# A change to a kernel

A Trainium2 kernel in Tile for eight cores. Each change is traced through the code before it is run; then its result is given, and at the end why.

## The inputs

From the reference program:

~~~python
kernel_name = 'mk_xattn_ffn_d1_seqx_r2_837a37'
~~~

The reference program's inputs, by name, type and shape, before any split over the cores:

~~~text
x: bfloat16 [4, 1024, 1024]
ctx_1024: bfloat16 [4, 1024, 512]
L0_xattn_in_proj_w: bfloat16 [1024, 512]
L0_xattn_conv_w: bfloat16 [1024, 4]
L0_xattn_conv_b: bfloat16 [1024]
L0_xattn_x_proj_w: bfloat16 [64, 1024]
L0_xattn_dt_proj_w: bfloat16 [1024, 32]
L0_xattn_dt_proj_b: bfloat16 [1024]
L0_xattn_A_log: bfloat16 [1024, 16]
L0_xattn_D: bfloat16 [1024]
L0_ffn_switch_w: bfloat16 [8, 1048576]
L0_ffn_switch_b: bfloat16 [8]
L0_ffn_w1: bfloat16 [8, 64, 64]
L0_ffn_b1: bfloat16 [8, 64]
L0_ffn_w2: bfloat16 [8, 64, 64]
L0_ffn_b2: bfloat16 [8, 64]
L0_ffn_w3: bfloat16 [1024, 1024]
L0_ffn_b3: bfloat16 [1024]
~~~

## The kernel

This version passes the check below. Lines that stand in the diff are not repeated here, as marked.

~~~python
# ... lines 1 to 4 stand in the diff
dt = mybir.dt
AF = mybir.ActivationFunctionType
ALU = mybir.AluOpType
AX = mybir.AxisListType
G = [list(range(8))]
M8 = ("core_a", "core_b", "hbm")
# ... lines 11 to 30 stand in the diff
    es = ExitStack()
# ... lines 32 to 102 stand in the diff
                nc.vector.bn_stats(st[:, i, :], v)
            mv = work.tile([128, 2], f32, name="mv" + tag)
            nc.vector.bn_aggr(mv[:], st[:].rearrange("p a b -> p (a b)"))
            r = work.tile([128, 3], f32, name="r" + tag)
            nc.vector.tensor_scalar(r[:, 0:1], mv[:, 1:2], 1e-5, None, ALU.add)
# ... lines 108 to 193 stand in the diff
        b3r = const.tile([1, 1024], bf, name="b3r")
        ones1 = const.tile([1, 128], bf, name="ones1")
# ... lines 196 to 203 stand in the diff
            nc.vector.memset(onesf[:], 1.0)
            nc.sync.dma_start(b3r[:], ins["L0_ffn_b3"].unsqueeze(0))
# ... lines 206 to 257 stand in the diff
                nc.tensor.matmul(lg[32 * g:32 * g + 32, 0:256], xn[:, i * 32:(i + 1) * 32], sw[:, :, i * 32:(i + 1) * 32],
                                 start=(i < 4), stop=(i >= 28), tile_position=(0, 32 * g))
            lm = work.tile([128, 8, 32], f32, name="lm")
# ... lines 261 to 273 stand in the diff
            nc.vector.tensor_reduce(lo[:], pl[:, 0:64].rearrange("p (r e) -> p e r", r=8), AX.X, ALU.add)
            nc.vector.tensor_tensor(lo[:], lo[:], swb[:], ALU.add)
            mx = work.tile([128, 8], f32, name="mx")
            nc.vector.max(mx[:], lo[:])
            ix = work.tile([128, 8], dt.uint32, name="ix")
            nc.vector.max_index(ix[:], mx[:], lo[:])
            ng = work.tile([128, 1], f32, name="ng")
            nc.vector.tensor_scalar(ng[:], mx[:, 0:1], -1.0, None, ALU.mult)
            pe = work.tile([128, 8], f32, name="pe")
            se = work.tile([128, 1], f32, name="se")
            nc.scalar.activation(pe[:], mx[:], AF.Exp, bias=ng[:], accum_out=se[:])
            nc.vector.reciprocal(se[:], se[:])
            gt = work.tile([128, 2], f32, name="gt")
            nc.vector.tensor_scalar(gt[:], pe[:, 0:2], se[:], None, ALU.mult)
            pidx = [nc.tensor.value_load(ix[0:1, k:k + 1], min_val=0, max_val=7) for k in range(2)]
            aidx = [nc.scalar.value_load(ix[0:1, k:k + 1], min_val=0, max_val=7) for k in range(2)]
            W2g = work.tile([128, 2, 128], bf, name="W2g")
            b2s = work.tile([128, 2], f32, name="b2s")
            for k in range(2):
# ... lines 293 to 312 stand in the diff
                nc.tensor.matmul(p[:], ones1[:], b3r[:, h * 512:(h + 1) * 512], start=False, stop=False)
# ... lines 314 to 332 stand in the diff
~~~

## The check

Each version is built for the chip and then run in the instruction-level simulator with its race detector on. The run must end, and the outputs must be finite and agree with the reference within bounds. A version can fail by a data race, a semaphore race, a deadlock, NaN or inf, wrong values, a read of memory that it has not written, or a refusal by the build. The simulator fills memory that was never written with NaN and refuses most reads of bytes that still belong to an earlier tile. Tile gives a tile its slot at its first write; tiles of one tag take their slots in the order in which the code first writes them, while other ready work may be reordered; a deadlock over slots is found when the kernel is built.

## Change 1, to the kernel above

~~~diff
--- before.py
+++ after.py
@@ -1,4 +1,3 @@
-import numpy as np
 from concourse import mybir
 import concourse.bass as bass
 from concourse.masks import make_identity
@@ -11,20 +10,13 @@
 def input_shard_spec():
     return {
         "x": (None, M8, None),
-        "L0_xattn_in_proj_w": (M8, None),
-        "L0_xattn_conv_w": (M8, None),
-        "L0_xattn_conv_b": (M8,),
-        "L0_xattn_x_proj_w": (None, M8),
-        "L0_xattn_dt_proj_w": (M8, None),
-        "L0_xattn_dt_proj_b": (M8,),
-        "L0_xattn_A_log": (M8, None),
-        "L0_xattn_D": (M8,),
+        "L0_xattn_A_log": (None, M8),
         "L0_ffn_switch_w": (None, M8),
     }
 def kernel(tc, ins, outs):
     nc = tc.nc
     bf, f32 = dt.bfloat16, dt.float32
-    NB, L, NS = 4, 1024, 16
+    NB = 4
     out = outs[0]
     ins = {k: v[tuple(slice(None) for _ in v.shape)] for k, v in ins.items()}
     from contextlib import ExitStack
@@ -32,71 +24,118 @@
     with es:
         P = lambda name, bufs, **k: es.enter_context(tc.tile_pool(name=name, bufs=bufs, **k))
         const = P("const", 1)
+        one = P("one", 1)
         work = P("work", 2)
-        scan = P("scan", 3)
-        one = P("one", 1)
-        bcp = P("bcp", 3)
-        psp = P("psp", 6, space=bass.MemoryType.PSUM)
-        psy = P("psy", 2, space=bass.MemoryType.PSUM)
+        ddp = P("ddp", 3)
+        gatp = P("gatp", 4)
+        yrp = P("yrp", 2)
+        dap = P("dap", 3)
+        prp = P("prp", 2)
+        gen = P("gen", 2, space=bass.MemoryType.PSUM)
+        dbp = P("dbp", 2, space=bass.MemoryType.PSUM)
+        ysp = P("ysp", 1, space=bass.MemoryType.PSUM)
         dram = P("dram", 1, space=bass.MemoryType.DRAM)
-        def ps(n=512, d=f32):
-            return psp.tile([128, n], d, name="ps", tag="ps")
-        cnt = [0]
-        def exchange(dst, src, **kw):
-            with tc.collective(replica_groups=G, shared_outs=[dst], sems=1) as cc:
-                (recv,) = cc.sems
-                inc = cc.remote_dma_broadcast_einops(dst, src, remote_sem=recv, **kw)
-                cc.wait_inc(recv, inc, acquire=[dst])
+        es.enter_context(tc.manual_schedule(engines={mybir.EngineType.Pool}))
+        def ps(d=f32):
+            return gen.tile([128, 512 if d == f32 else 1024], d, name="ps", tag="ps")
+        flip = [0]
+        def ps0(d=f32):
+            flip[0] += 1
+            if flip[0] % 2:
+                return ps(d)
+            t = dbp.tile([128, 1024], f32, name="db", tag="db")
+            if d == f32:
+                return t[:, 0:512]
+            return t[:].bitcast(bf)[:, 0:1024]
+        ev = [0]
+        def evac(o, i):
+            ev[0] += 1
+            if ev[0] % 2:
+                nc.scalar.copy(o, i)
+            else:
+                nc.vector.tensor_copy(o, i)
+        pid_s = nc.sync.partition_id()
+        pid_t = nc.tensor.partition_id()
+        bigA = one.tile([128, 8192], bf, name="bigA", tag="bigA")
+        ipT = bigA[:, 0:4096].rearrange("p (k e) -> p k e", k=4)
+        cdiag = bigA[:, 4096:8192].rearrange("p (e j c) -> p e j c", e=8, j=4)
+        ipn_t = yrp.tile([128, 4096], bf, name="yr", tag="yr")
+        ipn = ipn_t[:].rearrange("p (e d) -> p e d", e=8)
+        ipv = ins["L0_xattn_in_proj_w"].rearrange("(e p) d -> p e d", p=128)
+        def load_ctx(bs):
+            nb = len(bs)
+            t = one.tile([128, 8192], bf, name="bigB", tag="bigB")
+            cN = t[:, 0:1536].rearrange("p (b d) -> p b d", b=3)[:, 0:nb, :]
+            cH = t[:, 1536:3072].rearrange("p (b d) -> p b d", b=3)[:, 0:nb, :]
+            cT = t[:, 3072:3072 + 4 * nb * 131].rearrange("p (k b l) -> p k b l", k=4, b=nb)
+            xin = t[:, 4644:4644 + 8 * nb * 131].rearrange("p (e b l) -> p e b l", e=8, b=nb)
+            for i, b in enumerate(bs):
+                nc.sync.dma_start(cN[:, i, :], ins["ctx_1024"][b, bass.ds(pid_s * 128, 128), :])
+            for i, b in enumerate(bs):
+                nc.sync.dma_start(cH[0:3, i, :], ins["ctx_1024"][b, bass.ds((pid_s * 128 + 1021) % 1024, 3), :])
+            return cN, cH, cT, xin
+        for q in range(4):
+            nc.scalar.dma_start(ipn[:, 2 * q:2 * q + 2, :], ipv[:, 2 * q:2 * q + 2, :])
+        ctx0 = load_ctx([0])
         ident = const.tile([128, 128], bf, name="ident")
         make_identity(nc, ident[:])
-        ctxN0 = None
-        def load_ctx(b):
-            t = one.tile([128, 8, 512], bf, name="ctxN")
-            v = ins["ctx_1024"][b].rearrange("(t p) d -> p t d", p=128)
-            for q in range(4):
-                nc.sync.dma_start(t[:, 2 * q:2 * q + 2, :], v[:, 2 * q:2 * q + 2, :])
-            return t
-        ipw = const.tile([128, 512], bf, name="ipw")
-        nc.scalar.dma_start(ipw[:], ins["L0_xattn_in_proj_w"][:, :])
-        ctx0 = load_ctx(0)
-        small = const.tile([128, 4 + 32 + 16], bf, name="small")
-        nc.scalar.dma_start(small[:, 0:4], ins["L0_xattn_conv_w"][:, :])
-        nc.scalar.dma_start(small[:, 4:36], ins["L0_xattn_dt_proj_w"][:, :])
-        nc.scalar.dma_start(small[:, 36:52], ins["L0_xattn_A_log"][:, :])
-        vec = const.tile([128, 3], bf, name="vec")
-        nc.scalar.dma_start(vec[:, 0:1], ins["L0_xattn_conv_b"].unsqueeze(1))
-        nc.scalar.dma_start(vec[:, 1:2], ins["L0_xattn_dt_proj_b"].unsqueeze(1))
-        nc.scalar.dma_start(vec[:, 2:3], ins["L0_xattn_D"].unsqueeze(1))
-        xpw = const.tile([64, 128], bf, name="xpw")
-        nc.scalar.dma_start(xpw[:], ins["L0_xattn_x_proj_w"][:, :])
+        sml = const.tile([128, 8, 4 + 32 + 2 + 2], bf, name="sml")
+        nc.scalar.dma_start(sml[:, :, 0:4], ins["L0_xattn_conv_w"].rearrange("(e p) j -> p e j", p=128))
+        nc.scalar.dma_start(sml[:, :, 4:36], ins["L0_xattn_dt_proj_w"].rearrange("(e p) j -> p e j", p=128))
+        nc.scalar.dma_start(sml[:, :, 36:38], ins["L0_xattn_A_log"].rearrange("(e p) j -> p e j", p=128))
+        row8 = const.tile([16, 128], bf, name="row8")
+        nc.scalar.dma_start(row8[0:8, :], ins["L0_xattn_conv_b"].rearrange("(e p) -> e p", p=128))
+        nc.scalar.dma_start(row8[8:16, :], ins["L0_xattn_D"].rearrange("(e p) -> e p", p=128))
+        xpn_t = one.tile([128, 1024], bf, name="w3n", tag="w3n")
+        xpn = xpn_t[0:64, :]
+        nc.sync.dma_start(xpn, ins["L0_xattn_x_proj_w"][:, :])
+        dtT = const.tile([33, 1024], bf, name="dtT")
+        nc.sync.dma_start(dtT[32:33, :], ins["L0_xattn_dt_proj_b"].unsqueeze(0))
         xt = const.tile([128, 4, 1024], bf, name="xt")
         for b in range(NB):
             nc.scalar.dma_start(xt[:, b, :], ins["x"][b])
-        smf = const.tile([128, 4 + 3], f32, name="smf")
-        nc.vector.tensor_copy(smf[:, 0:4], small[:, 0:4])
-        nc.vector.tensor_copy(smf[:, 4:7], vec[:])
-        convb, dtb, Dv = smf[:, 4:5], smf[:, 5:6], smf[:, 6:7]
-        Aneg = const.tile([128, 16], f32, name="Aneg")
-        nc.scalar.activation(Aneg[:], small[:, 36:52], AF.Exp)
+        selt = const.tile([3, 8, 3], bf, name="selt")
+        nc.vector.memset(selt[:], 0.0)
+        nc.vector.tensor_copy(selt[:, 1:8, :], ident[0:3, 0:3].unsqueeze(1).broadcast_to([3, 7, 3]))
+        sel2 = const.tile([2, 2, 128], bf, name="sel2")
+        nc.vector.tensor_copy(sel2[:], ident[0:2, 0:2].unsqueeze(2).broadcast_to([2, 2, 128]))
+        smf = const.tile([128, 8, 6], f32, name="smf")
+        nc.vector.tensor_copy(smf[:, :, 0:4], sml[:, :, 0:4])
+        p = ps0(bf)
+        nc.tensor.transpose(p[:, 0:16], row8[:], ident[0:16, 0:16])
+        nc.vector.tensor_copy(smf[:, :, 4:6], p[:, 0:16].rearrange("p (j e) -> p e j", j=2))
+        Aneg = const.tile([128, 8, 2], f32, name="Aneg")
+        nc.scalar.activation(Aneg[:], sml[:, :, 36:38], AF.Exp)
         nc.vector.tensor_scalar(Aneg[:], Aneg[:], -1.0, None, ALU.mult)
-        cdiag = const.tile([128, 5, 128], bf, name="cdiag")
-        for j in range(4):
-            nc.vector.tensor_scalar(cdiag[:, j, :], ident[:], smf[:, j:j + 1], None, ALU.mult)
-        nc.vector.tensor_scalar(cdiag[:, 4, :], ident[:], Dv, None, ALU.mult)
-        p = ps(1024, bf)
-        ipT = const.tile([128, 4, 128], bf, name="ipT")
         for k in range(4):
-            nc.tensor.transpose(p[:, k * 128:(k + 1) * 128], ipw[:, k * 128:(k + 1) * 128], ident[:])
-        nc.vector.tensor_copy(ipT[:].rearrange("p a b -> p (a b)"), p[:, 0:512])
-        p = ps(1024, bf)
-        nc.tensor.transpose(p[:, 0:64], xpw[:], ident[0:64, 0:64])
-        nc.tensor.transpose(p[0:32, 128:256], small[:, 4:36], ident[:])
-        xpT = const.tile([128, 64], bf, name="xpT")
-        nc.vector.tensor_copy(xpT[:], p[:, 0:64])
-        dtT = const.tile([32, 128], bf, name="dtT")
-        nc.vector.tensor_copy(dtT[:], p[0:32, 128:256])
-        mhalf = const.tile([128, 4], f32, name="mhalf")
+            p = ps0(bf)
+            for e in range(8):
+                nc.tensor.transpose(p[:, e * 128:(e + 1) * 128], ipn[:, e, k * 128:(k + 1) * 128], ident[:])
+            evac(ipT[:, k, :], p[:, 0:1024])
+        for e in range(8):
+            for j in range(4):
+                if j < 3:
+                    nc.vector.tensor_scalar(cdiag[:, e, j, :], ident[:], smf[:, e, j:j + 1], None, ALU.mult)
+                else:
+                    nc.gpsimd.tensor_scalar(cdiag[:, e, j, :], ident[:], smf[:, e, j:j + 1], 1.0, ALU.mult, ALU.mult)
+        p = ps0(bf)
+        xpT = const.tile([128, 8, 64], bf, name="xpT")
+        for e in range(8):
+            nc.tensor.transpose(p[:, e * 64:(e + 1) * 64], xpn[:, e * 128:(e + 1) * 128], ident[0:64, 0:64])
+        evac(xpT[:].rearrange("p a b -> p (a b)"), p[:, 0:512])
+        p = ps0(bf)
+        for e in range(8):
+            nc.tensor.transpose(p[0:32, e * 128:(e + 1) * 128], sml[:, e, 4:36], ident[:])
+        evac(dtT[0:32, :], p[0:32, 0:1024])
+        diagD = const.tile([128, 8, 128], bf, name="diagD")
+        for e in range(8):
+            nc.gpsimd.tensor_scalar(diagD[:, e, :], ident[:], smf[:, e, 5:6], 1.0, ALU.mult, ALU.mult)
+        mhalf = const.tile([128, 1], f32, name="mhalf")
         nc.vector.memset(mhalf[:], -0.5)
+        u = const.tile([128, 8, 4, 128], bf, name="u")
+        dd = [None] * NB
+        gat = {}
+        diagB, Cb, BTf, crec = {}, {}, {}, {}
         def ln_stats(views, tag):
             st = work.tile([128, 2, 6], f32, name="st" + tag)
             for i, v in enumerate(views):
@@ -108,86 +147,141 @@
             nc.gpsimd.tensor_tensor(r[:, 1:2], r[:, 0:1], mhalf[:, 0:1], ALU.pow)
             nc.vector.scalar_tensor_tensor(r[:, 2:3], mv[:, 0:1], -1.0, r[:, 1:2], ALU.mult, ALU.mult)
             return r[:, 1:2], r[:, 2:3]
-        sz = const.tile([128, 4, 1024], bf, name="sz")
-        def make_sz(b):
-            rs, nm = ln_stats([xt[:, b, 0:512], xt[:, b, 512:1024]], "z")
-            nc.scalar.activation(sz[:, b, :], xt[:, b, :], AF.Silu, bias=nm, scale=rs)
-        bcd = [dram.tile([32, 1024], bf, name=f"bcd{b}") for b in range(NB)]
-        def prep(b, ctxN):
-            ctxT = one.tile([128, 4, 1024], bf, name="ctxT")
+        def prep(bs, bufs4, pp, chunk):
+            cN, cH, cT, xin = bufs4
+            nb = len(bs)
+            b0 = bs[0]
+            W = nb * 128
             for k in range(4):
-                p = ps(1024, bf)
-                for t in range(8):
-                    nc.tensor.transpose(p[:, t * 128:(t + 1) * 128], ctxN[:, t, k * 128:(k + 1) * 128], ident[:])
-                if k % 2 == 0:
-                    nc.scalar.copy(ctxT[:, k, :], p[:])
+                p = pp()
+                pv = p[:, 0:nb * 131].rearrange("p (b l) -> p b l", b=nb)
+                for i in range(nb):
+                    nc.tensor.matmul(pv[:, i, 3:131], cN[:, i, k * 128:(k + 1) * 128], ident[:], start=True, stop=True)
+                    nc.tensor.matmul(pv[:, i, 0:3], cH[0:3, i, k * 128:(k + 1) * 128],
+                                     selt[:].rearrange("p a b -> p (a b)")[:, bass.ds(pid_t * 3, 3)], start=True, stop=True)
+                evac(cT[:, k, :, :], pv)
+            yield
+            uv = u[:, :, b0:b0 + nb, :]
+            for e in range(8):
+                p = pp()
+                pv = p[:, 0:nb * 131]
+                for k in range(4):
+                    nc.tensor.matmul(pv, ipT[:, k, e * 128:(e + 1) * 128], cT[:, k, :, :].rearrange("p b l -> p (b l)"), start=(k == 0), stop=(k == 3))
+                evac(xin[:, e, :, :].rearrange("p b l -> p (b l)"), pv)
+                if e % chunk == chunk - 1:
+                    yield
+            for e in range(8):
+                p = pp()
+                pv = p[:, 0:W].rearrange("p (b l) -> p b l", b=nb)
+                for j in range(4):
+                    nc.tensor.matmul(pv, cdiag[:, e, j, :], xin[:, e, :, j:j + 128], start=(j == 0), stop=(j == 3))
+                nc.scalar.activation(uv[:, e, :, :], pv, AF.Silu, bias=smf[:, e, 4:5])
+                if e % chunk == chunk - 1 and e < 7:
+                    yield
+            p = pp()
+            for e in range(8):
+                nc.tensor.matmul(p[0:64, 0:W].rearrange("p (b l) -> p b l", b=nb), xpT[:, e, :], uv[:, e, :, :], start=(e == 0), stop=(e == 7))
+            xdt = one.tile([33, W], bf, name="xdt", tag="xdt%d" % nb)
+            xdc = one.tile([64, nb, 128], bf, name="xdc", tag="xdc%d" % nb)
+            nc.scalar.copy(xdt[0:32, :], p[0:32, 0:W])
+            nc.vector.memset(xdt[32:33, :], 1.0)
+            nc.vector.tensor_copy(xdc[32:64, :, :].rearrange("p b l -> p (b l)"), p[32:64, 0:W])
+            p = pp()
+            for i in range(nb):
+                for e in range(8):
+                    nc.tensor.matmul(p[:, i * 32:i * 32 + 16], uv[:, e, i, :], xpT[:, e, 32:48], start=(e == 0), stop=(e == 7))
+            BTs = one.tile([128, nb, 16], bf, name="BTs", tag="BTs%d" % nb)
+            nc.vector.tensor_copy(BTs[:], p[:, 0:nb * 32].rearrange("p (b n) -> p b n", n=32)[:, :, 0:16])
+            yield
+            BTr = one.tile([128, nb, 8, 2], bf, name="BTr", tag="BTr%d" % nb)
+            cr = one.tile([2, nb, 8, 128], bf, name="crec") if nb == 1 else dram.tile([2, nb, 8, 128], bf, name="crecd")
+            yield "want"
+            with tc.collective(replica_groups=G, shared_outs=[BTr[:], cr[:]], sems=2) as cc:
+                yield "in"
+                s0, s1 = cc.sems
+                i0 = cc.remote_dma_broadcast_einops(BTr[:], BTs[:], remote_sem=s0, rearrange="R p b (S j) -> S p b R j")
+                i1 = cc.remote_dma_broadcast_einops(cr[:], xdc[48:64, :, :], remote_sem=s1, rearrange="R (S j) b f -> S j b R f")
+                cc.wait_inc(s0, i0, acquire=[BTr[:]])
+                cc.wait_inc(s1, i1, acquire=[cr[:]])
+            BF = one.tile([128, nb, 8, 2], f32, name="BTf", tag="BTf%d" % nb)
+            for i, b in enumerate(bs):
+                dd[b] = ddp.tile([128, 8, 2, 128], bf, name="dd", tag="dd")
+                crec[b] = cr[:, i, :, :]
+                BTf[b] = BF[:, i, :, :]
+            eg = 4 if nb == 1 else 1
+            du = one.tile([128, 8, 3, 128], bf, name="du", tag="du")
+            for e0 in range(0, 8, eg):
+                p = pp()
+                for e in range(e0, e0 + eg):
+                    nc.tensor.matmul(p[:, (e - e0) * W:(e - e0 + 1) * W], dtT[:, e * 128:(e + 1) * 128], xdt[:, :], start=True, stop=True)
+                if nb == 1:
+                    nc.scalar.activation(dd[b0][:, e0:e0 + 4, 0, :], p[:, 0:512].rearrange("p (e l) -> p e l", e=4), AF.Softplus)
                 else:
-                    nc.scalar.copy(ctxT[:, k, :], p[:])
-            xin = work.tile([128, 1028], bf, name="xin")
-            nc.vector.memset(xin[:, 0:4], 0.0)
-            for h in range(2):
-                p = ps()
-                for k in range(4):
-                    nc.tensor.matmul(p[:], ipT[:, k, :], ctxT[:, k, h * 512:(h + 1) * 512], start=(k == 0), stop=(k == 3))
-                nc.scalar.copy(xin[:, 4 + h * 512:4 + (h + 1) * 512], p[:])
-            u = work.tile([128, 1024], bf, name="u")
-            xd_part = one.tile([64, 1024], bf, name="xdp")
-            for h in range(2):
-                p = ps()
-                for j in range(4):
-                    nc.tensor.matmul(p[:], cdiag[:, j, :], xin[:, 1 + j + h * 512:1 + j + h * 512 + 512], start=(j == 0), stop=(j == 3))
-                nc.scalar.activation(u[:, h * 512:(h + 1) * 512], p[:], AF.Silu, bias=convb)
-            for h in range(2):
-                p = ps()
-                nc.tensor.matmul(p[0:64, :], xpT[:], u[:, h * 512:(h + 1) * 512], start=True, stop=True)
-                nc.scalar.copy(xd_part[:, h * 512:(h + 1) * 512], p[0:64, :])
-            rec = one.tile([64, 8, 128], bf, name="xrec")
-            exchange(rec[:], xd_part[:].rearrange("p (s f) -> p s f", s=8), rearrange="R p S f -> S p R f")
-            p = ps()
+                    dl = work.tile([128, 3, 128], bf, name="dl")
+                    nc.scalar.activation(dl[:], p[:, 0:W].rearrange("p (b l) -> p b l", b=3), AF.Softplus)
+                    nc.vector.tensor_tensor(du[:, e0, :, :], dl[:], uv[:, e0, :, :], ALU.mult)
+                    for i, b in enumerate(bs):
+                        nc.gpsimd.tensor_copy(dd[b][:, e0, 0, :], dl[:, i, :])
+                    if e0 % chunk == chunk - 1:
+                        yield
+            for i, b in enumerate(bs):
+                for hh in range(2):
+                    sl = slice(4 * hh, 4 * hh + 4)
+                    if nb == 1:
+                        nc.vector.tensor_tensor(du[:, sl, 0, :], dd[b][:, sl, 0, :], uv[:, sl, 0, :], ALU.mult)
+                    p = ps(bf) if nb > 1 else ps0(bf)
+                    for e in range(4 * hh, 4 * hh + 4):
+                        nc.tensor.transpose(p[:, e * 128:(e + 1) * 128], du[:, e, i, :], ident[:])
+                    nc.scalar.copy(dd[b][:, sl, 1, :], p[:, hh * 512:hh * 512 + 512].rearrange("p (e l) -> p e l", e=4))
+                yield
+            nc.vector.tensor_copy(BF[:], BTr[:])
+        def bc_setup(b):
+            diagB[b] = work.tile([128, 2, 8, 128], bf, name="diagB")
             for r in range(8):
-                nc.tensor.matmul(p[0:64, 0:128], ident[0:64, 0:64], rec[:, r, :], start=(r == 0), stop=(r == 7))
-            xs = work.tile([64, 128], bf, name="xs")
-            nc.scalar.copy(xs[:], p[0:64, 0:128])
-            xd = work.tile([64, 8, 128], bf, name="xd")
-            exchange(xd[:], xs[:], repeat="R p f -> S p R f")
-            xdf = xd[:].rearrange("p s f -> p (s f)")
-            nc.sync.dma_start(bcd[b][:], xdf[32:64, :])
-            delta = work.tile([128, 1024], bf, name="delta")
-            for h in range(2):
-                p = ps()
-                nc.tensor.matmul(p[:], dtT[:], xdf[0:32, h * 512:(h + 1) * 512], start=True, stop=True)
-                nc.scalar.activation(delta[:, h * 512:(h + 1) * 512], p[:], AF.Softplus, bias=dtb)
-            du = work.tile([128, 1024], bf, name="du")
-            nc.vector.tensor_tensor(du[:], delta[:], u[:], ALU.mult)
-            return u, delta, du
-        def scan_stage(b, u, delta, du):
-            py = [psy.tile([128, 512], f32, name=f"py{h}", tag="py") for h in range(2)]
-            for h in range(2):
-                nc.tensor.matmul(py[h][:], cdiag[:, 4, :], u[:, h * 512:(h + 1) * 512], start=True, stop=False)
-            for n in range(NS):
-                if n % 2 == 0:
-                    Bb = bcp.tile([128, 2, 1024], bf, name="Bb")
-                    nc.sync.dma_start(Bb[:], bcd[b][n:n + 2, :].unsqueeze(0).broadcast_to([128, 2, 1024]))
-                    Cb = bcp.tile([128, 2, 1024], bf, name="Cb")
-                    nc.sync.dma_start(Cb[:], bcd[b][16 + n:16 + n + 2, :].unsqueeze(0).broadcast_to([128, 2, 1024]))
-                dA = scan.tile([128, 1024], f32, name="dA")
-                nc.scalar.activation(dA[:], delta[:], AF.Exp, scale=Aneg[:, n:n + 1])
-                db = scan.tile([128, 1024], bf, name="db")
-                nc.vector.tensor_tensor(db[:], du[:], Bb[:, n % 2, :], ALU.mult)
-                hh = scan.tile([128, 1024], bf, name="hh")
-                nc.vector.tensor_tensor_scan(hh[:], dA[:], db[:], 0.0, ALU.mult, ALU.add)
-                pr = scan.tile([128, 1024], bf, name="pr")
-                nc.gpsimd.tensor_tensor(pr[:], hh[:], Cb[:, n % 2, :], ALU.mult)
+                for n in range(2):
+                    nc.scalar.activation(diagB[b][:, n, r, :], ident[:], AF.Copy, scale=BTf[b][:, r, n:n + 1])
+            Cb[b] = work.tile([128, 2, 1024], bf, name="Cb")
+            if b > 0:
+                nc.sync.dma_start(Cb[b][:], crec[b].rearrange("j r f -> j (r f)").unsqueeze(0).broadcast_to([128, 2, 1024]))
+                return
+            for n in range(2):
                 for h in range(2):
-                    nc.tensor.matmul(py[h][:], ident[:], pr[:, h * 512:(h + 1) * 512], start=False, stop=(n == NS - 1))
-            yg = one.tile([128, 1024], bf, name="yg")
-            for h in range(2):
-                nc.vector.tensor_tensor(yg[:, h * 512:(h + 1) * 512], py[h][:], sz[:, b, h * 512:(h + 1) * 512], ALU.mult)
-            yr = work.tile([128, 8, 128], bf, name="yr")
-            exchange(yr[:], yg[:].rearrange("p (s f) -> p s f", s=8), rearrange="R p S f -> S p R f")
-            return yr
-        sw = const.tile([128, 8, 1024], bf, name="sw")
-        w3T = const.tile([128, 8, 1024], bf, name="w3T")
+                    p = ps()
+                    nc.tensor.matmul(p[:], sel2[:, n, :], crec[b].rearrange("p r f -> p (r f)")[:, h * 512:(h + 1) * 512], start=True, stop=True)
+                    nc.scalar.copy(Cb[b][:, n, h * 512:(h + 1) * 512], p[:])
+        def gather(b, gs):
+            for g in gs:
+                gat[b, g] = gatp.tile([128, 8, 2, 2, 128], bf, name="gat", tag="gat")
+            with tc.collective(replica_groups=G, shared_outs=[gat[b, g][:] for g in gs], sems=len(gs)) as cc:
+                yield
+                for s, g in zip(cc.sems, gs):
+                    dst = gat[b, g][:].rearrange("p r a t l -> p r (a t l)")
+                    inc = cc.remote_dma_broadcast_einops(dst, dd[b][:, 2 * g:2 * g + 2, :, :].rearrange("p a t l -> p (a t l)"),
+                                                         remote_sem=s, repeat="R p f -> S p R f")
+                    cc.wait_inc(s, inc, acquire=[gat[b, g][:]])
+        szT = const.tile([128, 4, 1024], bf, name="szT")
+        def make_sz():
+            szn = yrp.tile([128, 4096], bf, name="yr", tag="yr")
+            for b in range(NB):
+                rs, nm = ln_stats([xt[:, b, 0:512], xt[:, b, 512:1024]], "z")
+                nc.scalar.activation(szn[:, b * 1024:(b + 1) * 1024], xt[:, b, :], AF.Silu, bias=nm, scale=rs)
+            yield
+            szr = yrp.tile([128, 4096], bf, name="yr", tag="yr")
+            yield "want"
+            with tc.collective(replica_groups=G, shared_outs=[szr[:]], sems=1) as cc:
+                yield "in"
+                (s,) = cc.sems
+                inc = cc.remote_dma_broadcast_einops(szr[:].rearrange("p (b r f) -> p b r f", b=4, r=8),
+                                                     szn[:].rearrange("p (b s f) -> p b s f", b=4, s=8),
+                                                     remote_sem=s, rearrange="R p b S f -> S p b R f")
+                cc.wait_inc(s, inc, acquire=[szr[:]])
+            yield
+            for b in range(NB):
+                p = ps(bf)
+                for r in range(8):
+                    nc.tensor.transpose(p[:, r * 128:(r + 1) * 128], szr[:, b * 1024 + r * 128:b * 1024 + (r + 1) * 128], ident[:])
+                nc.scalar.copy(szT[:, b, :], p[:])
+                yield
         W1 = const.tile([128, 8 * 128], bf, name="W1")
         W2 = const.tile([128, 8 * 128], bf, name="W2")
         b12 = const.tile([128, 2, 8], f32, name="b12")
@@ -196,8 +290,14 @@
         onesf = const.tile([128, 128], f32, name="onesf")
         swb = const.tile([128, 8], f32, name="swb")
         mask = const.tile([128, 8, 32], bf, name="mask")
+        ffn = {}
         def setup_ffn():
+            sw_t = one.tile([128, 8192], bf, name="bigA", tag="bigA")
+            sw = sw_t[:].rearrange("p (e d) -> p e d", e=8)
             swv = ins["L0_ffn_switch_w"].rearrange("e (l d) -> l e d", d=1024)
+            w3_t = one.tile([128, 8192], bf, name="bigB", tag="bigB")
+            w3T = w3_t[:].rearrange("p (k f) -> p k f", k=8)
+            ffn["sw"], ffn["w3T"] = sw, w3T
             for e in range(8):
                 nc.sync.dma_start(sw[:, e, :], swv[:, e, :])
             nc.vector.memset(ones1[:], 1.0)
@@ -206,52 +306,70 @@
             swb16 = work.tile([128, 8], bf, name="swb16")
             nc.sync.dma_start(swb16[:], ins["L0_ffn_switch_b"].unsqueeze(0).broadcast_to([128, 8]))
             nc.vector.tensor_copy(swb[:], swb16[:])
-            for e in range(8):
-                for g in range(4):
-                    pass
-            nc.vector.tensor_copy(
-                mask[:],
-                ident[:].rearrange("p (g d) -> p g d", g=4)[:, 0:1, :].broadcast_to([128, 8, 32]))
+            idv = ident[:].rearrange("p (g d) -> p g d", g=4)
+            nc.vector.tensor_copy(mask[:], idv[:, 0:1, :].broadcast_to([128, 8, 32]))
             for g in range(1, 4):
-                nc.vector.tensor_tensor(
-                    mask[:], mask[:],
-                    ident[:].rearrange("p (g d) -> p g d", g=4)[:, g:g + 1, :].broadcast_to([128, 8, 32]), ALU.add)
+                nc.vector.tensor_tensor(mask[:], mask[:], idv[:, g:g + 1, :].broadcast_to([128, 8, 32]), ALU.add)
+            yield
             for wi, (wname, Wt, bname) in enumerate((("L0_ffn_w1", W1, "L0_ffn_b1"), ("L0_ffn_w2", W2, "L0_ffn_b2"))):
-                nat = one.tile([128, 8, 128], bf, name="wnat")
+                nat_t = one.tile([128, 1024], bf, name="w3n", tag="w3n")
+                nat = nat_t[:].rearrange("p (e f) -> p e f", e=8)
                 nc.vector.memset(nat[:], 0.0)
                 v = ins[wname].rearrange("e a b -> a e b")
                 nc.sync.dma_start(nat[0:64, :, 0:64], v)
                 nc.sync.dma_start(nat[64:128, :, 64:128], v)
-                p = ps(1024, bf)
+                p = ps(bf)
                 for e in range(8):
                     nc.tensor.transpose(p[:, e * 128:(e + 1) * 128], nat[:, e, :], ident[:])
                 nc.scalar.copy(Wt[:], p[:])
                 bn = one.tile([8, 128], bf, name="bnat")
                 nc.sync.dma_start(bn[:, 0:64], ins[bname][:, :])
                 nc.sync.dma_start(bn[:, 64:128], ins[bname][:, :])
-                p = ps(1024, bf)
+                p = ps(bf)
                 nc.tensor.transpose(p[:, 0:8], bn[:], ident[0:8, 0:8])
                 nc.vector.tensor_copy(b12[:, wi, :], p[:, 0:8])
+                yield
             for j in range(8):
-                w3n = work.tile([128, 1024], bf, name="w3n")
+                w3n = one.tile([128, 1024], bf, name="w3n", tag="w3n")
                 nc.sync.dma_start(w3n[:], ins["L0_ffn_w3"][j * 128:(j + 1) * 128, :])
-                p = ps(1024, bf)
+                p = ps(bf)
                 for k in range(8):
                     nc.tensor.transpose(p[:, k * 128:(k + 1) * 128], w3n[:, k * 128:(k + 1) * 128], ident[:])
                 nc.scalar.copy(w3T[:, :, j * 128:(j + 1) * 128], p[:].rearrange("p (k f) -> p k f", k=8))
-        def token_stage(b, yr):
+                yield
+        ysum, yrec = {}, {}
+        def y_start(b):
+            ysum[b] = ysp.tile([128, 1024], f32, name="ys")
+            for e in range(8):
+                nc.tensor.matmul(ysum[b][:, e * 128:(e + 1) * 128], u[:, e, b, :], diagD[:, e, :], start=(e % 4 == 0), stop=False)
+        def y_add(b, g):
+            yr = yrec[b, g]
+            for a in range(2):
+                e = 2 * g + a
+                for r in range(8):
+                    for n in range(2):
+                        nc.tensor.matmul(ysum[b][:, e * 128:(e + 1) * 128], yr[:, r, 2 * a + n, :], ident[:], start=False,
+                                         stop=(e % 4 == 3 and r == 7 and n == 1))
+        tk = {}
+        od = [dram.tile([8, 128, 1024], bf, name=f"od{b}") for b in range(NB)]
+        def token_a(b):
+            yg = one.tile([128, 1024], bf, name="tt", tag="tt")
+            for h in range(2):
+                sl = slice(h * 512, (h + 1) * 512)
+                nc.vector.tensor_tensor(yg[:, sl], ysum[b][:, sl], szT[:, b, sl], ALU.mult)
             px = [ps() for _ in range(2)]
             for h in range(2):
-                nc.tensor.matmul(px[h][:], ident[:], xt[:, b, h * 512:(h + 1) * 512], start=True, stop=False)
-                for r in range(4):
-                    nc.tensor.matmul(px[h][:, r * 128:(r + 1) * 128], yr[:, 4 * h + r, :], ident[:], start=False, stop=(r == 3))
+                sl = slice(h * 512, (h + 1) * 512)
+                nc.tensor.matmul(px[h][:], ident[:], xt[:, b, sl], start=True, stop=False)
+                nc.tensor.matmul(px[h][:], ident[:], yg[:, sl], start=False, stop=True)
             rs, nm = ln_stats([px[0][:], px[1][:]], "t")
-            xn = one.tile([128, 1024], bf, name="xn")
+            xn = one.tile([128, 1024], bf, name="xn", tag="xn")
             x1 = one.tile([128, 1024], bf, name="x1")
             for h in range(2):
                 nc.scalar.activation(xn[:, h * 512:(h + 1) * 512], px[h][:], AF.Identity, bias=nm, scale=rs)
             for h in range(2):
                 nc.scalar.copy(x1[:, h * 512:(h + 1) * 512], px[h][:])
+            sw = ffn["sw"]
             lg = ps()
             for i in range(32):
                 g = i % 4
@@ -261,13 +379,22 @@
             nc.vector.tensor_tensor(lm[:].rearrange("p a b -> p (a b)"), lg[:, 0:256], mask[:].rearrange("p a b -> p (a b)"), ALU.mult)
             lp = work.tile([128, 8], f32, name="lp")
             nc.vector.tensor_reduce(lp[:], lm[:], AX.X, ALU.add)
-            lr = work.tile([128, 8, 8], f32, name="lr")
-            exchange(lr[:], lp[:], repeat="R p f -> S p R f")
-            p = ps(1024, bf)
+            p = ps(bf)
             for k in range(8):
                 nc.tensor.transpose(p[:, k * 128:(k + 1) * 128], xn[:, k * 128:(k + 1) * 128], ident[:])
             xnT = one.tile([128, 1024], bf, name="xnT")
             nc.scalar.copy(xnT[:], p[:])
+            tk[b] = (x1, xnT, lp)
+        def token_b(b):
+            x1, xnT, lp = tk[b]
+            w3T = ffn["w3T"]
+            lr = work.tile([128, 8, 8], f32, name="lr")
+            with tc.collective(replica_groups=G, shared_outs=[lr[:]], sems=1) as cc:
+                yield
+                (s,) = cc.sems
+                inc = cc.remote_dma_broadcast_einops(lr[:], lp[:], remote_sem=s, repeat="R p f -> S p R f")
+                cc.wait_inc(s, inc, acquire=[lr[:]])
+            yield
             pl = ps()
             nc.tensor.matmul(pl[:, 0:64], onesf[:], lr[:].rearrange("p a b -> p (a b)"), start=True, stop=True)
             lo = work.tile([128, 8], f32, name="lo")
@@ -293,20 +420,22 @@
                 nc.scalar.activation(W2g[:, k, :], W2[:, bass.ds(aidx[k] * 128, 128)], AF.Copy, scale=gt[:, k:k + 1])
                 nc.scalar.activation(b2s[:, k:k + 1], b12[:, 1, bass.ds(aidx[k], 1)], AF.Copy, scale=gt[:, k:k + 1])
             nc.vector.tensor_tensor(b2s[:, 0:1], b2s[:, 0:1], b2s[:, 1:2], ALU.add)
-            hk = one.tile([128, 2, 1024], bf, name="hk")
+            hk_t = one.tile([128, 3072], bf, name="du", tag="du")
+            hk = hk_t[:, 0:2048].rearrange("p (k f) -> p k f", k=2)
             for k in range(2):
                 for h in range(2):
                     p = ps()
                     nc.tensor.matmul(p[:], W1[:, bass.ds(pidx[k] * 128, 128)], xnT[:, h * 512:(h + 1) * 512], start=True, stop=True)
                     nc.scalar.activation(hk[:, k, h * 512:(h + 1) * 512], p[:], AF.Gelu, bias=b12[:, 0, bass.ds(aidx[k], 1)])
-            tt = one.tile([128, 1024], bf, name="tt")
+            tt = one.tile([128, 1024], bf, name="tt", tag="tt")
             for h in range(2):
                 p = ps()
                 nc.tensor.matmul(p[:], ident[:], xnT[:, h * 512:(h + 1) * 512], start=True, stop=False)
                 for k in range(2):
                     nc.tensor.matmul(p[:], W2g[:, k, :], hk[:, k, h * 512:(h + 1) * 512], start=False, stop=(k == 1))
                 nc.scalar.activation(tt[:, h * 512:(h + 1) * 512], p[:], AF.Identity, bias=b2s[:, 0:1])
-            ob = one.tile([128, 1024], bf, name="ob")
+            yield
+            ob = one.tile([128, 1024], bf, name="xn", tag="xn")
             for h in range(2):
                 p = ps()
                 nc.tensor.matmul(p[:], ident[:], x1[:, h * 512:(h + 1) * 512], start=True, stop=False)
@@ -314,19 +443,118 @@
                 for k in range(8):
                     nc.tensor.matmul(p[:], tt[:, k * 128:(k + 1) * 128], w3T[:, k, h * 512:(h + 1) * 512], start=False, stop=(k == 7))
                 nc.scalar.copy(ob[:, h * 512:(h + 1) * 512], p[:])
-            og = one.tile([128, 8, 1024], bf, name="og")
-            exchange(og[:], ob[:], repeat="R p f -> S p R f")
-            ov = out[b].rearrange("(r p) f -> p r f", p=128)
+            with tc.collective(replica_groups=G, shared_outs=[od[b][:]], sems=1) as cc:
+                yield
+                (s,) = cc.sems
+                inc = cc.remote_dma_broadcast_einops(od[b][:], ob[:], remote_sem=s, repeat="R p f -> S R p f")
+                cc.wait_inc(s, inc, acquire=[od[b][:]])
+            ov = out[b].rearrange("(r p) f -> r p f", p=128)
             for q in range(4):
-                nc.sync.dma_start(ov[:, 2 * q:2 * q + 2, :], og[:, 2 * q:2 * q + 2, :])
-        st = prep(0, ctx0)
-        make_sz(0)
-        yr_prev = None
-        for b in range(NB):
-            yr = scan_stage(b, *st)
-            if b == 0:
-                setup_ffn()
-            if b + 1 < NB:
-                st = prep(b + 1, load_ctx(b + 1))
-                make_sz(b + 1)
-            token_stage(b, yr)
+                nc.sync.dma_start(ov[2 * q:2 * q + 2], od[b][2 * q:2 * q + 2])
+        def drain(g):
+            for _ in g:
+                pass
+        drain(prep([0], ctx0, ps0, 8))
+        drain(gather(0, [0, 1, 2, 3]))
+        bc_setup(0)
+        gsz = make_sz()
+        next(gsz)
+        ctx1 = load_ctx([1, 2, 3])
+        def background():
+            yield from gsz
+            yield from prep([1, 2, 3], ctx1, ps, 2)
+            yield from setup_ffn()
+        bgen = background()
+        bg_state = {"done": False, "hold": None}
+        def bg_next():
+            if bg_state["done"]:
+                return None
+            try:
+                return next(bgen)
+            except StopIteration:
+                bg_state["done"] = True
+                return None
+        gq = []
+        for b in range(1, NB):
+            for g in range(4):
+                gq.append((b, g))
+        tok = {}
+        pr = None
+        for T in range(NB * 16):
+            b, i = divmod(T, 16)
+            g, j = divmod(i, 4)
+            a, n = divmod(j, 2)
+            e = 2 * g + a
+            if i == 0:
+                if b > 0:
+                    bc_setup(b)
+            if i == 3:
+                if b > 0:
+                    y_add(b - 1, 3)
+                    token_a(b - 1)
+                y_start(b)
+            elif j == 3:
+                y_add(b, g - 1)
+            if i == 9 and b > 0:
+                tok[b - 1] = token_b(b - 1)
+            open_g = None
+            tag = None
+            if j == 0:
+                pr = prp.tile([128, 2, 2, 1024], bf, name="pr")
+            if j == 3:
+                yrec[b, g] = yrp.tile([128, 8, 4, 128], bf, name="yr", tag="yr")
+            dA = dap.tile([128, 8, 128], f32, name="dA")
+            nc.scalar.activation(dA[:], gat[b, g][:, :, a, 0, :], AF.Exp, scale=Aneg[:, e, n:n + 1])
+            db = dbp.tile([128, 1024], f32, name="db", tag="db")
+            for r in range(8):
+                nc.tensor.matmul(db[:, r * 128:(r + 1) * 128], gat[b, g][:, r, a, 1, :], diagB[b][:, n, r, :], start=True, stop=True)
+            h_ = dap.tile([128, 1024], bf, name="hh")
+            nc.vector.tensor_tensor_scan(h_[:], dA[:].rearrange("p r f -> p (r f)"), db[:], 0.0, ALU.mult, ALU.add)
+            def cmult():
+                nc.gpsimd.tensor_tensor(pr[:, a, n, :], h_[:], Cb[b][:, n, :], ALU.mult)
+            if j == 3:
+                yr = yrec[b, g]
+                with tc.collective(replica_groups=G, shared_outs=[yr[:]], sems=1) as cc:
+                    cmult()
+                    (s,) = cc.sems
+                    inc = cc.remote_dma_broadcast_einops(yr[:], pr[:].rearrange("p a n (s f) -> p (a n) s f", s=8),
+                                                         remote_sem=s, rearrange="R p a S f -> S p R a f")
+                    cc.wait_inc(s, inc, acquire=[yr[:]])
+            else:
+                opened = None
+                if j == 1 and b + 1 < NB and b > 0 and g > 0:
+                    opened = gather(b + 1, [g - 1])
+                elif j == 1 and b > 0 and g == 0:
+                    opened = gather(b, [3])
+                elif b == 0 and i == 13:
+                    opened = gather(1, [0, 1, 2])
+                elif b > 0 and i == 10:
+                    opened = tok[b - 1]
+                elif b > 1 and i == 2:
+                    opened = tok[b - 2]
+                elif b == 0 and bg_state["hold"] == "want":
+                    opened = bgen
+                if opened is None:
+                    cmult()
+                elif opened is bgen:
+                    bg_next()
+                    cmult()
+                    bg_state["hold"] = bg_next()
+                elif opened in tok.values():
+                    next(opened)
+                    cmult()
+                    next(opened, None)
+                else:
+                    next(opened)
+                    cmult()
+                    next(opened, None)
+            if b > 0 and i == 11:
+                next(tok[b - 1], None)
+            if bg_state["hold"] != "want" and (b == 0 or not bg_state["done"]) and j != 2:
+                for _ in range(2):
+                    if bg_state["hold"] != "want":
+                        bg_state["hold"] = bg_next()
+        drain(tok[2])
+        y_add(3, 3)
+        token_a(3)
+        drain(token_b(3))
~~~

### Trace

1. Hunks in order.
 - Header and sharding: drops numpy; only `L0_xattn_A_log` `(None, M8)` stays sharded among the scan weights, so each core owns 2 of 16 states.
 - Pools: PSUM `gen` 2, `dbp` 2, `ysp` 1; SBUF `ddp` 3, `gatp` 4, `yrp` 2, `dap` 3, `prp` 2; Pool engine scheduled manually.
 - Loads and constants: `bigA`, `bigB`, `selt`, `sel2`, `dtT` with 33 rows, `diagD`.
 - `prep` as a generator over 128 local tokens; `bc_setup`, `gather`, `make_sz`.
 - `setup_ffn` as a generator with `sw` in `bigA`, `w3T` in `bigB`.
 - `y_start`, `y_add`, `token_a`, `token_b`, shared tags `tt`, `xn`, `du`, DRAM `od`.
 - New 64-trip driver loop.

2. PSUM space. `ps` takes 512 fp32 or 1024 bf16, 2 KiB: 2 banks. `db` is 1024 fp32: 2×2 banks. `ys` is 4 KiB: 2 banks. The sum is 8, exactly what exists.

3. SBUF, bytes per partition, rounded to 32.
 - const: xt, u, szT 24576; dtT, diagD, W1, W2, b3r 10240; xpT 1024; sml 640; sel2, onesf, mask 1536; ident, row8, ones1 768; smf, Aneg, b12, selt, swb, mhalf 448. Total 39232.
 - one: bigA, bigB 32768; w3n, crec, tt, xn, x1, xnT 12288; du 6144; bnat 256; xdt/xdc 2048; BTs/BTr/BTf 512. Total 54016.
 - work: diagB, Cb 8192; lm 1024; dl 768; W2g 512; lr 256; LN tiles 256; ten small 320. 11328×2 = 22656.
 - ddp 12288, gatp 32768, yrp 16384, dap 18432, prp 16384.
 The sum is 212160. The Trainium skill's SBUF page leaves about 208 KiB after the descriptor scratch, of which about 212,800 bytes can be used. It fits with about 650 bytes left; any hidden allocation by a helper would be the danger, and none is printed.

4. Does the conv halo hold? `cH` loads rows `(pid_s * 128 + 1021) % 1024`, three of them: for core 1, 125 to 127; for core 0, 1021 to 1023. `selt[:, 0, :]` stays zero from the memset, and `bass.ds(pid_t * 3, 3)` picks it on core 0. The true largest start is 1021, so the rows stay inside. Whether the builder's range analysis of `%` is that tight is not shown; a looser one would refuse. Views in `bigB` for nb=3: cT ends at 3072+1572=4644, xin at 7788, below 8192.

5. Layout. `BTs` is [l, n]; its exchange gives `BTr[l, b, R, j]`. `db` = duT as stationary times `diagB`, which is du·B as [channel, l]. `pr` goes by `S p R a f`, and `y_add` turns `yr[:, r, 2*a+n, :]` into [f, channel], summing r and n. `szr[p,b,r,f]` transposed gives `szT[f, r*128+p]`, the old product in token layout. The dt bias comes through row 32, ones in `xdt` and bias in `dtT`. Meaning is preserved.

6. Accumulation bits. `y_start` uses `start=(e % 4 == 0)`: e=0 and e=4 each clear their own bank; e=1..3 find clear bits and overwrite. Later `y_add` uses `start=False`, so it adds. For groups open at once in one bank and quadrant, the Trainium skill's PSUM page allows a first clear only on the first matmul issued there. The `db` matmuls, each with start and stop, close before the next, so clearing earlier bits loses no data. `BTs` groups run sequentially per i, and closed columns are not touched again.

7. Is `prep([1,2,3])` far enough at T=13, when `gather(1, [0, 1, 2])` reads `dd[1]`? Background steps:
 - T0 reaches "want" of `gsz`; T1 opens and closes it, then szT 0 and 1; T3 szT 2 and 3.
 - T4: cT, xin 1; T5: xin 2, 3; T7: xin 4, conv 1; T8: conv 2, 3.
 - T9: the step after BTs, then "want"; T10 opens, runs `cmult`, closes, and reaches dt e0=1.
 - T11: e0=3, 5; T12: e0=7, then du for b=1.
 At T13 both halves of `dd[1]` are written. T13 does b=2 and 3, T15 writes `BF`, and `bc_setup(1)` at T16 finds it. The schedule closes by one step.

8. Slots of `gat`: (0,0..3) fill four. At T13 (1,0..2) need (0,0..2), last read at T11. (1,3) at T17 needs (0,3), last read at T15. For b=1, i=5 gathers (2,0) after (1,0) ended at i=3. For b=3 only i=1 gathers. `ddp` has 3 slots for 4 tiles; `dd[3]` takes that of `dd[0]`, whose gathers all precede the loop.

9. `yr` tag with two slots: ipn, szn, szr, then yr(0,0). szr waits for ipn, read in setup; yr(0,0) at T3 waits for szn, sent at T1; yr(0,1) at T7 waits for szr, transposed by T3. yr(0,2) at T11 waits for yr(0,0), read by `y_add(b, g - 1)` at T7. Across b, `y_add(b - 1, 3)` precedes yr(b,0) at i=3. No cycle appears.

10. Tokens. `token_a(b-1)` at i=3 writes xn, x1, yg. `token_b` runs at i=10 and 11 up to its yield before `ob`, then at i=2 of the next b reads x1, tt and closes. The next `token_a` at i=3 reuses those tags afterwards. `px` takes both `gen` slots; `lg` needs px[0], released by `nc.scalar.copy(x1...)`, which precedes it. `ysum` is read by `token_a` before `y_start(b)`. The last calls drain tok[2] first. `bigA` and `bigB` are refilled by `setup_ffn` from T15, after prep's last reads; w3T is complete by T21, before T26.

11. Pool in program order: each open collective contains only `cmult` or nothing between opening and sending, and `cmult` needs dA, db and Cb, made by earlier code. `ob` is computed before its collective opens. All cores trace the same order, so no peer waits on a later one. GpSimd's compute operands (`h_`, `Cb`, `dl`, `ident` and `smf` among them) are all SBUF. The scan takes one PSUM input, `db`, which VectorE may read.

12. Weighing: no fault follows from the lines. The riskiest access is the T13 gather of `dd[1]`, closed by the du yield at T12. Remaining risk is the margin of about 650 bytes, the range check on `%`, and remote writes into DRAM tiles. The forecast is a pass.

Verdict before the run: it passes the check (chance of passing: 70 in 100).

### Result

The version passed the check.

## Why change 1 passed

A near version deadlocked:

~~~text
concourse.bass_interp.DeadlockException: Deadlock detected!
Tile tt_3250 (needed by I-3251, InstTensorTensor from kernel.py::359) is waiting for a slot of tag 'tt' (without tag= or offset=, a tile's tag is its name) of pool 'one' (bufs=1); all of that tag's slots are held by tt_3113.
If the tiles on a line above must be live at the same time, raise bufs= for their tag or give some of them another tag.
Core 0, ins I-3252, InstTensorTensor from kernel.py::359 deadlocked waiting for instruction I-3251, InstTensorTensor from kernel.py::359 to start in instruction I-3252
[cut]
~~~

From that version to this one:

~~~diff
--- before.py
+++ after.py
@@ -555,8 +555,6 @@
                     if bg_state["hold"] != "want":
                         bg_state["hold"] = bg_next()
+        drain(tok[2])
         y_add(3, 3)
         token_a(3)
-        for q in (2, 3):
-            if q in tok:
-                drain(tok[q])
         drain(token_b(3))
~~~

The single-slot tags shared by `token_a` and `token_b` are where this could most easily break. `token_b(2)` writes `tt` at i=11 of b=3 and stops at the `yield` before `ob`; its last readers, the `w3T` matmuls, are traced only when the generator resumes. `token_a(3)` then writes `yg`, also `tag="tt"` in pool `one` (bufs=1). For b=0 and 1 the resumption comes from `elif b > 1 and i == 2`, one trip before the next `token_a` at i=3. For b=2 no such trip exists, so `drain(tok[2])` before `y_add(3, 3)` and `token_a(3)` stands in for it.

The near version drained `tok[2]` after `token_a(3)`. Its message has tt_3250, needed by an InstTensorTensor (the `yg` product), waiting for the slot held by tt_3113. The two versions differ only after the loop, where `token_a(3)` is the one stage that writes a `tt` tile by a tensor_tensor, and the `tt` tile before it in code order is `token_b(2)`'s. Reordering offers no escape. The matmuls that free that slot write `ps` tiles first written after `px`, and both `gen` slots stay with `px` until its last reads, the copies to `x1`, which come after the `px` matmuls that need `yg`.

The deciding rule is the stated check plus the message: tiles of one tag take slots in code order, so with bufs=1 a holder's last read must not need anything that waits behind the next taker.

The trace in hindsight. The forecast was right. Step 10 decided it: `token_b` reads `x1` and `tt` before the next `token_a` reuses the tags, and "The last calls drain tok[2] first". Step 12 instead called the T13 gather of `dd[1]` the riskiest access; that schedule recounts correctly, but the near run shows the tail order was the tight spot.

The recount gives 8 banks, 212160 bytes with about 650 left, 7788 elements in `bigB`, `dd[1]` finished at T12 and `w3T` at T21.

The pass settles three doubts for the build and simulator: the margin of about 650 bytes, the `%` range check, and remote writes into the DRAM tiles. Step 4's range doubt rested on unprinted builder behaviour. A chip run: not run.

To carry over. When a loop of paused generators shares bufs=1 tags with straight-line stages, check the drain after the loop as well as the steady trips: trace each held tile's last reader before the next tile of its tag is first written, or show that the reader needs nothing that waits behind that tile.
